# A change to a kernel

A Trainium2 kernel in raw Bass for eight cores. Each change is traced through the code before it is run; then its result is given, and at the end why.

## The inputs

From the reference program:

~~~python
kernel_name = 'mk_seq_postln_d1_jaxref_2048_7a1d29'
def setup_inputs(seed: int = 0):
    np.random.seed(seed)
    _w = jnp.asarray
    def _L0_attn_setup():
        import jax, jax.numpy as jnp
        import numpy as np
        B, T, D = (4, 2048, 2048)
        HS, NH, NG = (128, 16, 4)
        R = NH // NG
        key = jax.random.key(seed)
        ks = jax.random.split(key, 8)
        s = 0.02
        return {'x': jax.random.normal(ks[0], (B, T, D), dtype=jnp.float32), 'WQ': jax.random.normal(ks[1], (HS * NH, D), dtype=jnp.float32) * s, 'bQ': jax.random.normal(ks[2], (HS * NH,), dtype=jnp.float32) * s, 'WK': jax.random.normal(ks[3], (HS * NG, D), dtype=jnp.float32) * s, 'bK': jax.random.normal(ks[4], (HS * NG,), dtype=jnp.float32) * s, 'WV': jax.random.normal(ks[5], (HS * NG, D), dtype=jnp.float32) * s, 'bV': jax.random.normal(ks[6], (HS * NG,), dtype=jnp.float32) * s, 'proj': jax.random.normal(ks[7], (HS * NH, D), dtype=jnp.float32) * s}
    _L0_attn_in = _L0_attn_setup()
    def _L0_ffn_setup():
        import jax, jax.numpy as jnp
        import numpy as np
        B, S, H, I = (1, 64, 2048, 6144)
        def _quantized_matmul(x, w, scale):
            wq = w.astype(jnp.float8_e4m3fn).astype(x.dtype)
            y = jnp.einsum('bsi,io->bso', x, wq)
            return y * scale
        key = jax.random.key(seed)
        ks = jax.random.split(key, 7)
        return {'x': jax.random.normal(ks[0], (B, S, H), dtype=jnp.float32), 'gate_w': jax.random.normal(ks[1], (H, I), dtype=jnp.float32) * 0.02, 'up_w': jax.random.normal(ks[2], (H, I), dtype=jnp.float32) * 0.02, 'down_w': jax.random.normal(ks[3], (I, H), dtype=jnp.float32) * 0.02, 'gate_scale': jax.random.uniform(ks[4], (I,), dtype=jnp.float32, minval=0.5, maxval=1.5), 'up_scale': jax.random.uniform(ks[5], (I,), dtype=jnp.float32, minval=0.5, maxval=1.5), 'down_scale': jax.random.uniform(ks[6], (H,), dtype=jnp.float32, minval=0.5, maxval=1.5)}
    _L0_ffn_in = _L0_ffn_setup()
    _d = {
        "L0_attn_x": _L0_attn_in["x"],
        "L0_attn_WQ": _L0_attn_in["WQ"],
        "L0_attn_bQ": _L0_attn_in["bQ"],
        "L0_attn_WK": _L0_attn_in["WK"],
        "L0_attn_bK": _L0_attn_in["bK"],
        "L0_attn_WV": _L0_attn_in["WV"],
        "L0_attn_bV": _L0_attn_in["bV"],
        "L0_attn_proj": _L0_attn_in["proj"],
        "L0_ffn_gate_w": _L0_ffn_in["gate_w"],
        "L0_ffn_up_w": _L0_ffn_in["up_w"],
        "L0_ffn_down_w": _L0_ffn_in["down_w"],
        "L0_ffn_gate_scale": _L0_ffn_in["gate_scale"],
        "L0_ffn_up_scale": _L0_ffn_in["up_scale"],
        "L0_ffn_down_scale": _L0_ffn_in["down_scale"],
    }
    _x0 = _d["L0_attn_x"]
    _d["L0_attn_x"] = jax.random.normal(jax.random.fold_in(jax.random.key(seed), 1), (4, 2048, 2048), dtype=_x0.dtype)
    del _x0
    return _d
~~~

## The kernel

This version passes the check below. Parts that the changes do not touch are left out, as marked.

~~~python
import contextlib
import numpy as np
import ml_dtypes
import concourse.bass as bass
import concourse.mybir as mybir
from concourse.bass_utils import run_bass_kernel_spmd
from concourse.alu_op_type import AluOpType
AF = mybir.ActivationFunctionType
AX = mybir.AxisListType
F32 = mybir.dt.float32
BF16 = mybir.dt.bfloat16
I32 = mybir.dt.int32
ADD, SUB, MUL, MAXOP = AluOpType.add, AluOpType.subtract, AluOpType.mult, AluOpType.max
BAND, BOR = AluOpType.bitwise_and, AluOpType.bitwise_or
INV_SQRT_HS = 0.08838834764831845
B, T, D, I = 4, 2048, 2048, 6144
DC, IC, NQ, NTOK = D // 128, I // 128, 8, 1024
NCORES = 2 * B
CHUNKS = [[0, 3, 4, 7, 8, 11, 12, 15], [1, 2, 5, 6, 9, 10, 13, 14]]
EXT = [256 * (q + 1) for q in range(NQ)]
EXPBITS, HALFBIT = 0x7F800000, 0x00400000
SHIFT = float(2 ** 20)
MAGIC_MIN = 1.5 * 2.0 ** 14
PIECES = [(k, i, p) for i in range(2) for k in "gu" for p in range(2)]
NP_EARLY = len(PIECES)
STEP_P = []
# ... lines 27 to 33 left out
NPC = len(PIECES)
assert NPC == 288
ND_AT = [sum(1 for x in PIECES[:j + 1] if x[0] == "d") for j in range(NPC)]
PIECE = {x: j for j, x in enumerate(PIECES)}
NF0 = 42
SPILL = {x: j for j, x in enumerate((i, h) for i in range(IC) for h in range(2) if h or i >= NF0)}
NX = 96
KV_FIRST = {0: 0, 1: 16, 2: 64, 3: 80}
Q_FIRST = {0: 32, 1: 48}
SQN, XFN, WRN = 6, 4, 4
def phase_of(n):
    for sc, f in KV_FIRST.items():
        if f <= n < f + DC:
            return ("kv", sc, n - f)
    for h, f in Q_FIRST.items():
        if f <= n < f + DC:
            return ("q", h, n - f)
PHASES = [(0, "kv", 0, 0), (16, "kv", 1, 8), (32, "q", 0, 16), (48, "q", 1, 20), (64, "kv", 2, 24), (80, "kv", 3, 32)]
EVICT_AFTER = {f + DC - 1 + 5: (f, kind, k, e0) for f, kind, k, e0 in PHASES if f + DC - 1 + 5 < NX}
EVICT_END = PHASES[-1]
WQ_AT = {12 + (5 * w) // 4: w for w in range(DC)}
RND_A1 = {66: 1, 67: 1, 70: 1, 71: 1, 74: 1, 75: 1, 78: 1, 79: 1}
assert sum(RND_A1.values()) == NP_EARLY
NG = [(EXT[q] + 511) // 512 for q in range(NQ)]
GW = [[min(512, EXT[q] - 512 * g) for g in range(NG[q])] for q in range(NQ)]
G0 = [sum(NG[:q]) for q in range(NQ + 1)]
SCOL = [0, 512, 1024] + [0] * (NQ - 3)
GROUPS = [(q, g) for q in range(NQ) for g in range(NG[q])]
PROJ_AT = [0, 0, 2, 2, 0, 0, 0, 0]
SCORE_AT = [3, 4, 5, 6, 7, None, None, None]
def last_group(n):
    q, g = GROUPS[n]
    return g == NG[q] - 1
TURNS = [("p", *GROUPS[0]), ("p", *GROUPS[1])]
for _n, (_q, _g) in enumerate(GROUPS):
    if last_group(_n) and _q:
        TURNS.append(("z", _q - 1, -1))
    if _n + 2 < len(GROUPS):
        TURNS.append(("p", *GROUPS[_n + 2]))
TURNS.append(("z", NQ - 1, -1))
TURN = {x: j for j, x in enumerate(TURNS)}
def build_program():
    nc = bass.Bass("TRN2", target_bir_lowering=False)
    dram = lambda n, s, d, k="ExternalInput": nc.dram_tensor(n, s, d, kind=k).ap()
    x_seq_t = dram("x_seq_t", [D, T], F32)
    x_own_t = dram("x_own_t", [D, NTOK], F32)
    x_own = dram("x_own", [NQ, 128, D], F32)
# ... lines 81 to 100 left out
    BASE = 16512
    def at(n, kb, s, d):
        return nc.alloc_sbuf_tensor_at(n, s, d, offset=BASE + int(kb * 1024))
    def sem(n):
        return es.enter_context(nc.semaphore(n))
    BVI = at("BVI", 0, [128, 512], F32)
    QW = [at(f"QW{p}", 2 + 4 * p, [128, 1024], F32) for p in range(4)]
    QM = [at(f"QM{p}", 18 + 4 * p, [128, 1024], F32) for p in range(2)]
    WG = [at(f"WG{p}", 26 + 8 * p, [128, 2048], BF16) for p in range(2)]
    WU = [at(f"WU{p}", 30 + 8 * p, [128, 2048], BF16) for p in range(2)]
    KH = [at(f"KH{s}", 42 + 16 * s, [128, 2048], BF16) for s in range(4)]
    KL = [at(f"KL{s}", 46 + 16 * s, [128, 2048], BF16) for s in range(4)]
    VH = [at(f"VH{s}", 50 + 16 * s, [128, 2048], BF16) for s in range(4)]
    VL = [at(f"VL{s}", 54 + 16 * s, [128, 2048], BF16) for s in range(4)]
    WKR = [at(f"WKR{i}", 58 + 4 * i, [128, 512], F32) for i in range(WRN)]
    WVR = [at(f"WVR{i}", 60 + 4 * i, [128, 512], F32) for i in range(WRN)]
    WQH = at("WQH", 74, [128, DC * 512], BF16)
    WQL = at("WQL", 90, [128, DC * 512], BF16)
    WQX = [at("WQXa", 106, [128, 2048], F32), at("WQXb", 2, [128, 2048], F32)]
    WQT = at("WQT", 114, [128, 1024], F32)
    WQR = [at(f"WQR{i}", 118 + 2 * i, [128, 512], F32) for i in range(2)]
    QZ = at("QZ", 106, [128, 8 * 2 * 4 * 128], BF16)
    WKH = at("WKH", 122, [128, DC * 512], BF16)
    WKL = at("WKL", 138, [128, DC * 512], BF16)
    WVH = at("WVH", 154, [128, DC * 512], BF16)
    WVL = at("WVL", 170, [128, DC * 512], BF16)
    SQH = [at(f"SQH{i}", 186 + 2 * i, [128, 512], BF16) for i in range(SQN)]
    SQL = [at(f"SQL{i}", 187 + 2 * i, [128, 512], BF16) for i in range(SQN)]
    XF = [at(f"XF{i}", 198 + 2 * i, [128, 512], F32) for i in range(XFN)]
    PSH = at("PSH", 122, [128, 4 * D], BF16)
    PSL = at("PSL", 138, [128, 4 * D], BF16)
# ... lines 132 to 135 left out
    ZH = at("ZH", 180, [128, 512], BF16)
    ZL = at("ZL", 181, [128, 512], BF16)
    PT = [at(f"PT{i}", 182 + 2 * i, [128, 1024], BF16) for i in range(3)]
    MSK = [at(f"MSK{i}", 188 + i, [128, 512], BF16) for i in range(2)]
    PRJ = [at(f"PRJ{i}", (2, 10, 18, 198)[i], [128, D], F32) for i in range(4)]
    R = [at(f"R{i}", 154 + 8 * i, [128, D], F32) for i in range(2)]
    XNH = [at(f"XNH{i}", 170 + 8 * i, [128, D], BF16) for i in range(2)]
    XNL = [at(f"XNL{i}", 174 + 8 * i, [128, D], BF16) for i in range(2)]
    XO = [at(f"XO{i}", 190 + 8 * i, [128, D], F32) for i in range(2)]
    XT = [at(f"XT{i}", 42 + 32 * i, [128, 4, 2, DC, 128], BF16) for i in range(2)]
    GS = [at(f"GS{i}", 190 + 2 * i, [128, 512], F32) for i in range(2)]
    FF = [at(f"FF{i}", 194 + 2 * i, [128, 512], F32) for i in range(2)]
    FO = [at(f"FO{i}", 198 + 2 * i, [128, 1024], BF16) for i in range(2)]
    DO = [at(f"DO{i}", 202 + 2 * i, [128, 1024], BF16) for i in range(2)]
    F0 = [at(f"F0_{i}", 106 + 2 * i, [128, 1024], BF16) for i in range(NF0)]
    WD = [at(f"WD{i}", 2 + 4 * i, [128, 2048], BF16) for i in range(6)]
    DSC = at("DSC", 26, [128, D], F32)
    Y = [at(f"Y{i}", 42 + 8 * i, [128, D], F32) for i in range(4)]
    F0T = at("F0T", 106 + 2 * NF0, [128, 1024 * (IC - NF0)], BF16)
    F1 = [at(f"F1_{g}", (74 if g < 4 else 106) + 8 * g, [128, 4096], BF16) for g in range(12)]
    WDL = WD[0:2] + [at(f"WDL{i}", 106 + 4 * i, [128, 2048], BF16) for i in range(8)] + \
        [at(f"WDL{i}", 34 + 4 * (i - 8), [128, 2048], BF16) for i in range(8, 10)]
    TD = [at(f"TD{i}", 202 + 2 * i, [128, 512], F32) for i in range(2)]
    small = [BASE + 206 * 1024]
    def sm(n, cols, d=F32):
        t = nc.alloc_sbuf_tensor_at(n, [128, cols], d, offset=small[0])
        small[0] += -(-cols * (2 if d == BF16 else 4) // 32) * 32
        assert small[0] <= 229344
        return t
    IDB = sm("IDB", 128, BF16)
    GSC, USC = sm("GSC", IC), sm("USC", IC)
    BQR, BQ8, BQS, BK = sm("BQR", 16), sm("BQ8", 8), sm("BQS", 4), sm("BK", 4)
    NEGM = [sm(f"NEGM{i}", 1) for i in range(2)]
    RS = [sm(f"RS{i}", 4) for i in range(2)]
    RSUM = sm("RSUM", 1)
    RR = [sm(f"RR{i}", 1) for i in range(4)]
    STATS = sm("STATS", 96)
    MV, VE, SD, R0, T1, RSTD, NMR = [sm(n, 8) for n in ("MV", "VE", "SD", "R0", "T1", "RSTD", "NMR")]
    with contextlib.ExitStack() as st:
        PSA = st.enter_context(nc.psum_tensor("PSA", [128, 2048], F32))
        PSB = st.enter_context(nc.psum_tensor("PSB", [128, 2048], F32))
    with contextlib.ExitStack() as st:
        st.enter_context(nc.psum_tensor("PSA_again", [128, 2048], F32))
        TB = [st.enter_context(nc.psum_tensor(f"TB{i}", [128, 1024], BF16)) for i in range(4)]
    bank = [PSA[:, 512 * i:512 * (i + 1)] for i in range(4)] + [PSB[:, 512 * i:512 * (i + 1)] for i in range(4)]
# ... lines 181 to 191 left out
    s_wqa, s_wqr, s_wqh, s_wql = sem("wq_halved"), sem("wq_reduced"), sem("wq_hi"), sem("wq_lo")
    s_bk7, s_eh, s_el = sem("bank_summed"), sem("bank_hi"), sem("bank_lo")
    s_s, s_mx, s_ex, s_rr = sem("scores"), sem("max_ready"), sem("exp_done"), sem("rowsum_ready")
    s_ph, s_t, s_ev, s_pv = sem("p_split"), sem("pz_transposed"), sem("pzt_copied"), sem("pv_matmul")
    s_z, s_zh, s_zl = sem("z_scaled"), sem("z_hi"), sem("z_lo")
    s_pj = [sem(f"proj_in{p}") for p in range(4)]
    s_psh, s_psl = sem("proj_hi"), sem("proj_lo")
    s_xo = [sem(f"xo_in{p}") for p in range(2)]
    s_pm, s_ra, s_var, s_sd, s_rstd = sem("out_matmul"), sem("out_added"), sem("var_ready"), sem("std_ready"), sem("rstd_ready")
    s_nh, s_n1, s_nl = sem("xn_hi"), sem("xn_done"), sem("xn_lo")
    s_th = [sem(f"xn_hi_turned{p}") for p in range(2)]
# ... lines 203 to 207 left out
    s_gm, s_um, s_gs, s_f, s_fh, s_fl = sem("gate_matmul"), sem("up_matmul"), sem("silu_done"), sem("f_done"), sem("f_hi"), sem("f_lo")
# ... lines 209 to 213 left out
    def bank_done(e, f, kind, k, b):
        nb = 8 if kind == "kv" else 4
        if b == nb - 1:
            e.wait_ge(s_xd, f + DC)
        else:
            before = sum((7 if p[1] == "kv" else 3) for p in PHASES if p[0] < f)
            e.wait_ge(s_bk7, before + b + 1)
    def qz(q, hl, gg):
        o = ((q * 2 + hl) * 4 + gg) * 128
        return QZ[:, o:o + 128]
    def q_half(h, hl, oc):
        v = QZ[:].rearrange("p (q l g c) -> p q l g c", q=8, l=2, g=4)
        return v[:, 4 * h:4 * h + 4, hl, oc, :]
    def sy(e):
# ... lines 228 to 242 left out
        e.wait_ge(s_xd, NX - 4)
        for i in range(2):
            e.dma_start(out=MSK[i][:], in_=masks[i]).then_inc(s_msk, 16)
        e.wait_ge(s_psl, 4)
        e.dma_start(out=XO[1][:], in_=x_own[0]).then_inc(s_xo[1], 16)
        e.wait_ge(s_t, TURN["p", 7, 3] + 1)
        e.dma_start(out=XO[0][:], in_=x_own[1]).then_inc(s_xo[0], 16)
        for t in range(NQ):
            if t + 2 < NQ:
                e.wait_ge(s_ra, 4 * (t + 1))
                e.dma_start(out=XO[(t + 1) % 2][:], in_=x_own[t + 2]).then_inc(s_xo[(t + 1) % 2], 16)
            e.wait_ge(s_nh, t + 1)
            e.dma_start(out=XT[t // 4][:, t % 4, 0], in_=XNH[t % 2][:], transpose=True).then_inc(s_th[t % 2], 16)
            e.wait_ge(s_n1, t + 1)
            if t < 7:
                e.dma_start(out=sc_x1[t], in_=R[t % 2][:]).then_inc(s_x1o[t % 2], 16)
            e.wait_ge(s_nl, t + 1)
            e.dma_start(out=XT[t // 4][:, t % 4, 1], in_=XNL[t % 2][:], transpose=True).then_inc(s_tl[t % 2], 16)
        e.dma_start(out=sc_x1[7], in_=R[1][:]).then_inc(s_x1o[1], 16)
        for (i, h), m in SPILL.items():
            e.wait_ge(s_fl, 2 * i + h + 1)
            e.dma_start(out=sc_f[h, i], in_=FO[m % 2][:]).then_inc(s_fo[m % 2], 16)
            if i == 46 and h == 1:
# ... lines 266 to 268 left out
                for dk in range(6):
                    e.dma_start(out=WD[dk][:], in_=sc_d[dk]).then_inc(s_wd[dk], 16)
                e.wait_ge(s_um, 2 * 47)
                e.dma_start(out=DSC[:], in_=dscb).then_inc(s_ds, 16)
        for m in range(2):
            e.wait_ge(s_fo[m], 16 * (len(SPILL) // 2))
        e.dma_start(out=F0T[:].rearrange("p (i c) -> p i c", c=1024),
                    in_=sc_f[0, NF0:IC].rearrange("i p c -> p i c")).then_inc(s_f0, 16)
        for dk in range(6, 86):
            h, c, g = dk // 48, dk // 12 % 4, dk % 12
# ... lines 279 to 292 left out
                e.dma_start(out=WDL[dk - 62][:], in_=sc_d[dk - 26]).then_inc(s_wl3, 16)
        y_out(e, 1)
        e.wait_ge(s_yo, 16 * 11)
    def f1_load(e, g):
        e.dma_start(out=F1[g][:].rearrange("p (i c) -> p i c", c=1024),
                    in_=sc_f[1, 4 * g:4 * g + 4].rearrange("i p c -> p i c")).then_inc(s_f1[g], 16)
    def y_out(e, h):
        for t in range(4):
            if h and t == 3:
                for c in range(4):
                    sl = slice(c * 512, (c + 1) * 512)
                    e.wait_ge(s_yn, 8 + c)
                    e.dma_start(out=y[7][:, sl], in_=Y[3][:, sl]).then_inc(s_yo, 16)
            else:
                e.wait_ge(s_yn, 4 * h + t + 1)
                e.dma_start(out=y[4 * h + t], in_=Y[t][:]).then_inc(s_yo, 16)
    def gp(e):
# ... lines 310 to 316 left out
        def load(j):
            k, i, p = PIECES[j]
            src = {"g": wgate, "u": wup, "d": wdown}[k]
            e.dma_start(out=QW[j % 4][:], in_=src[i][:, p * 1024:(p + 1) * 1024]).then_inc(s_qw[j % 4], 16)
        e.wait_ge(s_wqa, DC)
        for j in range(4):
            load(j)
        for j in range(NP_EARLY):
            e.wait_ge(s_qd, j + 1)
            if j + 4 < NP_EARLY:
                load(j + 4)
        for r in range(4):
            for gg in range(4):
                src = proj[(gg + 4 * r) * 128:(gg + 4 * r + 1) * 128, :]
                if r == 0:
                    if gg == 3:
                        e.wait_ge(s_xl, NX)
                    e.dma_start(out=PRJ[gg][:], in_=src).then_inc(s_pj[gg], 16)
                else:
                    e.wait_ge(s_pj[gg], 16 * r)
                    e.dma_start(out=PRJ[gg][:], in_=src, accum_op=ADD).then_inc(s_pj[gg], 16)
        e.wait_ge(s_psl, 4)
        for j in range(NP_EARLY, NP_EARLY + 4):
            load(j)
        for j in range(NP_EARLY, NPC):
# ... lines 342 to 348 left out
    def ac(e):
        nv = [0]
        def shift(n, last):
            for j in range(nv[0], min(nv[0] + n, last)):
                e.wait_ge(s_qw[j % 4], 16 * (j // 4 + 1))
                if j >= 2:
                    e.wait_ge(s_qd, j - 1)
                e.activation(QM[j % 2][:], QW[j % 4][:], AF.Copy, bias=0.0, scale=SHIFT).then_inc(s_qv, 1)
            nv[0] = min(nv[0] + n, last)
        e.dma_start(out=XF[0][:], in_=x_seq_t[0:128, 0:512]).then_inc(s_xf[0], 16)
        e.wait_ge(s_zero, 1)
        e.activation(SD[:, 0:1], R0[:, 0:1], AF.Copy)
        for dst, src in ((IDB, eyeb), (BQR, bq), (BK, bk), (GSC, gsc), (USC, usc), (BVI, bvb)):
            e.dma_start(out=dst[:], in_=src).then_inc(s_const, 16)
        def evict_hi(f, kind, k, e0):
            if kind == "kv":
                for b in range(8):
                    bank_done(e, f, kind, k, b)
                    if b < 4:
                        e.activation(KH[k][:, b * 512:(b + 1) * 512], bank[b], AF.Identity,
                                     bias=BK[:, b:b + 1], scale=1.0).then_inc(s_eh, 1)
                    else:
                        e.activation(VH[k][:, (b - 4) * 512:(b - 3) * 512], bank[b], AF.Copy).then_inc(s_eh, 1)
            else:
                if k == 0:
                    e.wait_ge(s_bqs, 1)
                for oc in range(4):
                    bank_done(e, f, kind, k, oc)
                    e.activation(q_half(k, 0, oc), bank[4 * k + oc].rearrange("p (a b) -> p a b", b=128),
                                 AF.Identity, bias=BQS[:, oc:oc + 1], scale=1.0).then_inc(s_eh, 1)
        for n in range(NX):
            if n < DC and n:
                e.wait_ge(s_wr[n % WRN], 32 * (n // WRN + 1) - (16 if n % WRN == 0 else 0))
                e.activation(WKH[:, n * 512:(n + 1) * 512], WKR[n % WRN][:], AF.Copy)
                e.activation(WVH[:, n * 512:(n + 1) * 512], WVR[n % WRN][:], AF.Copy).then_inc(s_wh, 1)
            e.wait_ge(s_xf[n % XFN], 16 * (n // XFN + 1))
            if n >= SQN:
                e.wait_ge(s_xd, n - SQN + 1)
            e.activation(SQH[n % SQN][:], XF[n % XFN][:], AF.Copy).then_inc(s_xh, 1)
            if n == 0:
                e.wait_ge(s_wv0, 16)
                e.activation(WVH[:, 0:512], WVR[0][:], AF.Copy).then_inc(s_wh, 1)
            if n - 1 in WQ_AT:
                w = WQ_AT[n - 1]
                e.wait_ge(s_wqr, w + 1)
                e.activation(WQH[:, w * 512:(w + 1) * 512], WQR[w % 2][:], AF.Copy).then_inc(s_wqh, 1)
            if n in EVICT_AFTER:
                e.wait_ge(s_const, 96)
                evict_hi(*EVICT_AFTER[n])
            if n == 64:
                shift(1, NP_EARLY)
            if n in RND_A1:
                shift(1, NP_EARLY)
        evict_hi(*EVICT_END)
        def expo(q, g):
            if g == 0:
                e.wait_ge(s_mx, q + 1)
                if q >= 2:
                    e.wait_ge(s_ph, G0[q - 1])
                    e.wait_ge(s_rr, q - 1)
            w = GW[q][g]
            o = SCOL[q] + g * 512
            e.activation(P32[q % 2][:, g * 512:g * 512 + w], PSA[:, o:o + w], AF.Exp, bias=NEGM[q % 2][:],
                         scale=1.0, accum_out=RS[q % 2][:, g:g + 1]).then_inc(s_ex, 1)
        def pt_copy(q, g):
            n, j, w = G0[q] + g, TURN["p", q, g], GW[q][g]
            e.wait_ge(s_t, j + 1)
            if n >= 3:
                e.wait_ge(s_pv, n - 2)
            e.activation(PT[n % 3][:, 0:2 * w], TB[j % 2][:, 0:2 * w], AF.Copy).then_inc(s_ev, 1)
        def zt_copy(q):
            j = TURN["z", q, -1]
            e.wait_ge(s_t, j + 1)
            e.activation(QZ[:, q * 1024:(q + 1) * 1024], TB[j % 2][:], AF.Copy).then_inc(s_ev, 1)
        expo(0, 0)
        expo(1, 0)
        pt_copy(0, 0)
# ... lines 426 to 428 left out
        for q in range(NQ):
            x = SCORE_AT[q]
            for g in range(NG[q]):
                n = G0[q] + g
                if last_group(n) and q:
                    zt_copy(q - 1)
                if n + 2 < len(GROUPS):
                    pt_copy(*GROUPS[n + 2])
                if g == 0:
                    for gg in range(sum(PROJ_AT[:q]), sum(PROJ_AT[:q + 1])):
                        e.wait_ge(s_pj[gg], 64)
                        e.activation(PSH[:, gg * D:(gg + 1) * D], PRJ[gg][:], AF.Copy).then_inc(s_psh, 1)
                if x:
                    for k in range(NG[x]) if last_group(n) else ():
                        if k >= min(g, NG[x]):
                            expo(x, k)
                    if not last_group(n) and g < NG[x]:
                        expo(x, g)
            e.wait_ge(s_z, q + 1)
            e.activation(ZH[:], Z32[:], AF.Copy).then_inc(s_zh, 1)
        zt_copy(7)
        def norm(t):
            rs, nm = RSTD[:, t % 2:t % 2 + 1], NMR[:, t % 2:t % 2 + 1]
            e.wait_ge(s_rstd, t + 1)
            if t >= 2:
                e.wait_ge(s_th[t % 2], 16 * (t // 2))
            e.activation(XNH[t % 2][:], R[t % 2][:], AF.Identity, bias=nm, scale=rs).then_inc(s_nh, 1)
            e.activation(R[t % 2][:], R[t % 2][:], AF.Identity, bias=nm, scale=rs).then_inc(s_n1, 1)
# ... lines 457 to 459 left out
            norm(t)
        def silu(k):
            i, h = k // 2, k % 2
            e.wait_ge(s_gm, k + 1)
            if k >= 2:
                e.wait_ge(s_f, k - 1)
            e.activation(GS[h][:], bank[4 * (i % 2) + h], AF.Silu, scale=GSC[:, i:i + 1]).then_inc(s_gs, 1)
        def f_hi(k):
            i, h = k // 2, k % 2
            e.wait_ge(s_f, k + 1)
            m = SPILL.get((i, h))
            if m is not None and m >= 2:
                e.wait_ge(s_fo[m % 2], 16 * (m // 2))
            if k == 48:
                e.wait_ge(s_x1o[0], 64)
                e.wait_ge(s_x1o[1], 64)
            e.activation(f_slot(i, h)[:, 0:512], FF[h][:], AF.Copy).then_inc(s_fh, 1)
        e.wait_ge(s_psl, 4)
        shift(1, NPC)
        for i in range(IC + 1):
# ... lines 480 to 497 left out
    def f_slot(i, h):
        m = SPILL.get((i, h))
        return F0[i] if m is None else FO[m % 2]
    def dv(e):
        nr = [0]
        def rnd(n):
            for j in range(nr[0], nr[0] + n):
# ... lines 505 to 513 left out
                else:
                    out = (WG if k == "g" else WU)[i % 2][:, p * 1024:(p + 1) * 1024]
                    if i >= 2:
                        e.wait_ge(s_gm if k == "g" else s_um, 2 * (i - 1))
                e.tensor_scalar(mi, mi, EXPBITS, HALFBIT, BAND, BOR)
                e.drain()
                e.scalar_tensor_tensor(w[:], m[:], MAGIC_MIN, w[:], MAXOP, SUB)
# ... lines 521 to 523 left out
        def evict_lo(f, kind, k, e0):
            if kind == "kv":
                for b in range(8):
                    e.wait_ge(s_eh, e0 + b + 1)
                    if b < 4:
                        e.scalar_tensor_tensor(KL[k][:, b * 512:(b + 1) * 512], bank[b], BK[:, b:b + 1],
                                               KH[k][:, b * 512:(b + 1) * 512], ADD, SUB).then_inc(s_el, 1)
                    else:
                        o = (b - 4) * 512
                        e.tensor_tensor(VL[k][:, o:o + 512], bank[b], VH[k][:, o:o + 512], SUB).then_inc(s_el, 1)
            else:
                for oc in range(4):
                    e.wait_ge(s_eh, e0 + oc + 1)
                    e.scalar_tensor_tensor(q_half(k, 1, oc), bank[4 * k + oc].rearrange("p (a b) -> p a b", b=128),
                                           BQS[:, oc:oc + 1], q_half(k, 0, oc), ADD, SUB).then_inc(s_el, 1)
        def wq_lo(w):
            e.wait_ge(s_wqh, w + 1)
            e.tensor_tensor(WQL[:, w * 512:(w + 1) * 512], WQR[w % 2][:], WQH[:, w * 512:(w + 1) * 512], SUB
                            ).then_inc(s_wql, 1)
        e.memset(R0[:], 0.0).then_inc(s_zero, 1)
        for n in range(NX):
# ... lines 545 to 574 left out
            if n == 8:
# ... lines 576 to 578 left out
                e.drain()
                e.tensor_tensor(BQS[:], BQ8[:, 0:4], BQ8[:, 4:8], ADD).then_inc(s_bqs, 1)
                e.drain()
            if n in EVICT_AFTER:
# ... lines 583 to 586 left out
        def rowmax(q):
            e.wait_ge(s_s, q + 1)
            if q >= 2:
                e.wait_ge(s_ex, G0[q - 1])
            e.tensor_reduce(NEGM[q % 2][:], PSA[:, SCOL[q]:SCOL[q] + EXT[q]], AX.X, MAXOP, negate=True
                            ).then_inc(s_mx, 1)
        def p_split(q, first, end):
            for g in range(first, min(end, NG[q])):
                sl = slice(g * 512, g * 512 + GW[q][g])
                e.wait_ge(s_ex, G0[q] + g + 1)
                if q >= 2:
                    e.wait_ge(s_t, TURN["p", q - 2, min(g, NG[q - 2] - 1)] + 1)
                ph, pl = PHh[q % 2], PLl[q % 2]
                e.tensor_copy(ph[:, sl], P32[q % 2][:, sl])
                e.drain()
                e.tensor_tensor(pl[:, sl], P32[q % 2][:, sl], ph[:, sl], SUB).then_inc(s_ph, 1)
            if end < NG[q]:
                return
            e.tensor_reduce(RSUM[:], RS[q % 2][:, 0:NG[q]], AX.X, ADD)
            e.drain()
            e.reciprocal(RR[q % 4][:], RSUM[:])
            e.drain()
            e.tensor_single_scalar(RR[q % 4][:], RR[q % 4][:], INV_SQRT_HS, MUL).then_inc(s_rr, 1)
            e.drain()
        def proj_lo(gg):
            e.wait_ge(s_psh, gg + 1)
            sl = slice(gg * D, (gg + 1) * D)
            e.tensor_tensor(PSL[:, sl], PRJ[gg][:], PSH[:, sl], SUB).then_inc(s_psl, 1)
        rowmax(0)
        rowmax(1)
        p_split(0, 0, 4)
        rowmax(2)
        p_split(1, 0, 4)
        for q in range(NQ):
            for gg in range(sum(PROJ_AT[:q]), sum(PROJ_AT[:q + 1])):
                proj_lo(gg)
# ... lines 623 to 626 left out
            if q + 2 < NQ and NG[q + 2] > 3:
                p_split(q + 2, 3, 4)
            e.wait_ge(s_pv, G0[q + 1])
            if q:
                e.wait_ge(s_zh, q)
                e.wait_ge(s_zl, q)
            e.scalar_tensor_tensor(Z32[:], z_bank(q), RR[q % 4][:], BVI[:], MUL, ADD).then_inc(s_z, 1)
            e.drain()
            e.wait_ge(s_zh, q + 1)
            e.tensor_tensor(ZL[:], Z32[:], ZH[:], SUB).then_inc(s_zl, 1)
        def newton(c, done):
            cc = slice(c, c + 1)
# ... lines 639 to 649 left out
        def xn_lo(t):
            e.wait_ge(s_n1, t + 1)
            if t >= 2:
                e.wait_ge(s_tl[t % 2], 16 * (t // 2))
            e.tensor_tensor(XNL[t % 2][:], R[t % 2][:], XNH[t % 2][:], SUB).then_inc(s_nl, 1)
        for t in range(NQ):
            e.wait_ge(s_xo[(t + 1) % 2], 16 * (t // 2 + 1))
            if t >= 2:
                e.wait_ge(s_x1o[t % 2], 16 * (t // 2))
            for c in range(4):
                sl = slice(c * 512, (c + 1) * 512)
                e.wait_ge(s_pm, 4 * t + c + 1)
                e.tensor_tensor(R[t % 2][:, sl], bank[c], XO[(t + 1) % 2][:, sl], ADD).then_inc(s_ra, 1)
                e.drain()
                e.bn_stats(STATS[:, 6 * c:6 * c + 6], R[t % 2][:, sl])
                if c == 2 and t:
# ... lines 666 to 668 left out
            e.drain()
            e.tensor_single_scalar(VE[:, t % 2:t % 2 + 1], MV[:, 1:2], 1e-5, ADD).then_inc(s_var, 1)
            e.wait_ge(s_sd, t + 1)
            e.drain()
            newton(t % 2, s_rstd)
        xn_lo(7)
        for i in range(IC + 1):
            if i:
                for k in (2 * i - 2, 2 * i - 1):
                    h = k % 2
                    e.wait_ge(s_um, k + 1)
                    e.wait_ge(s_gs, k + 1)
                    if k >= 2:
                        e.wait_ge(s_fh, k - 1)
# ... lines 683 to 721 left out
    def d_bank(c):
        return 4 * (c % 2)
    def z_bank(q):
        return PSB[:, 1024 + 512 * (q % 2):1536 + 512 * (q % 2)]
    def pe(e):
        for n in range(NX):
# ... lines 728 to 738 left out
            if kind == "kv":
# ... lines 740 to 751 left out
                for ss in range(4):
# ... lines 753 to 758 left out
                    if ss == 3:
                        mm.then_inc(s_xd, 1)
                    elif sp:
                        mm.then_inc(s_bk7, 1)
            else:
                for oc in range(4):
# ... lines 765 to 771 left out
                    if oc == 3:
                        mm.then_inc(s_xd, 1)
                    elif sp:
                        mm.then_inc(s_bk7, 1)
        def scores(q):
            if q == 0:
                e.wait_ge(s_el, 36)
                e.wait_ge(s_const, 96)
                e.wait_ge(s_msk, 32)
            if q >= 3:
                e.wait_ge(s_ex, G0[2] if q == 3 else G0[q])
            for g in range(NG[q]):
                w, o = GW[q][g], SCOL[q] + 512 * g
                out = PSA[:, o:o + w]
                last = g == NG[q] - 1
                if q == 0:
                    e.wait_ge(s_el, 36)
                for oc in range(4):
                    kh, kl = KH[g][:, oc * 512:oc * 512 + w], KL[g][:, oc * 512:oc * 512 + w]
                    e.matmul(out, qz(q, 0, oc), kh, start=oc == 0, stop=False)
                    e.matmul(out, qz(q, 0, oc), kl, start=False, stop=False)
                    mm = e.matmul(out, qz(q, 1, oc), kh, start=False, stop=oc == 3 and not last)
                if last:
                    e.matmul(out, IDB[:], MSK[q % 2][:, 0:w], start=False, stop=True).then_inc(s_s, 1)
        def turn_free(j):
            if j >= 2:
                e.wait_ge(s_ev, j - 1)
        def p_transpose(q, g):
            n, j, w = G0[q] + g, TURN["p", q, g], GW[q][g]
            e.wait_ge(s_ph, n + 1)
            if n == 0:
                e.wait_ge(s_el, 40)
            turn_free(j)
            tb = TB[j % 2]
            for k, src in enumerate((PHh[q % 2], PLl[q % 2])):
                for b in range(w // 128):
                    mm = e.transpose(tb[:, k * w + b * 128:k * w + (b + 1) * 128],
                                     src[:, g * 512 + b * 128:g * 512 + (b + 1) * 128], IDB[:])
            mm.then_inc(s_t, 1)
        def values(q, g):
            n, w = G0[q] + g, GW[q][g]
            e.wait_ge(s_ev, TURN["p", q, g] + 1)
            if g == 0 and q >= 2:
                e.wait_ge(s_z, q - 1)
            nj = w // 128
            out = z_bank(q)
            for j in range(nj):
                ph, pl = PT[n % 3][:, j * 128:(j + 1) * 128], PT[n % 3][:, w + j * 128:w + (j + 1) * 128]
                vh, vl = VH[g][:, j * 512:(j + 1) * 512], VL[g][:, j * 512:(j + 1) * 512]
                e.matmul(out, ph, vh, start=g == 0 and j == 0, stop=False)
                e.matmul(out, ph, vl, start=False, stop=False)
                mm = e.matmul(out, pl, vh, start=False, stop=g == NG[q] - 1 and j == nj - 1)
            mm.then_inc(s_pv, 1)
        def z_transpose(q):
            j = TURN["z", q, -1]
            e.wait_ge(s_zl, q + 1)
            turn_free(j)
            tb = TB[j % 2]
            for k, src in enumerate((ZH, ZL)):
                for gg in range(4):
                    mm = e.transpose(tb[:, (k * 4 + gg) * 128:(k * 4 + gg + 1) * 128],
                                     src[:, gg * 128:(gg + 1) * 128], IDB[:])
            mm.then_inc(s_t, 1)
        scores(0)
        scores(1)
        scores(2)
        p_transpose(0, 0)
        p_transpose(1, 0)
        for n, (q, g) in enumerate(GROUPS):
            if last_group(n) and q:
                z_transpose(q - 1)
            values(q, g)
            if n + 2 < len(GROUPS):
                p_transpose(*GROUPS[n + 2])
            if g == 0 and SCORE_AT[q]:
                scores(SCORE_AT[q])
        def project(t, cols):
            e.wait_ge(s_ev, TURN["z", t, -1] + 1)
            if t == 0:
                e.wait_ge(s_psl, 4)
                e.wait_ge(s_ex, G0[8])
            for c in cols:
                if t:
                    e.wait_ge(s_ra, 4 * (t - 1) + c + 1)
                for gg in range(4):
                    zh, zl = qz(t, 0, gg), qz(t, 1, gg)
                    o = gg * D + c * 512
                    e.matmul(bank[c], zh, PSH[:, o:o + 512], start=gg == 0, stop=False)
                    e.matmul(bank[c], zh, PSL[:, o:o + 512], start=False, stop=False)
                    mm = e.matmul(bank[c], zl, PSH[:, o:o + 512], start=False, stop=gg == 3)
                mm.then_inc(s_pm, 1)
        for t in range(NQ):
            project(t, [0])
            if t == 0:
                z_transpose(7)
            project(t, [1, 2, 3])
        def gate_up(i, k, halves):
            wt = (WG, WU)[k][i % 2]
            e.wait_ge(s_qd, PIECE["gu"[k], i, 1] + 1)
            b = [bank[4 * (i % 2) + 2 * k + h].rearrange("p (a b) -> p a b", b=128) for h in range(2)]
            for h in halves:
                if i == 0:
                    e.wait_ge(s_ra, 28 + 2 * k + h + 1)
                    for p in range(2):
                        e.wait_ge(s_th[p], 32 * (h + 1))
                        e.wait_ge(s_tl[p], 32 * (h + 1))
                elif i == 1:
                    e.wait_ge(s_ev, len(TURNS))
                    e.wait_ge(s_z, NQ)
                elif i >= 2:
                    e.wait_ge((s_gs, s_f)[k], 2 * (i - 2) + h + 1)
            for d in range(DC):
                w = wt[:, d * 128:(d + 1) * 128]
                for h in halves:
                    e.matmul(b[h], w, XT[h][:, :, 0, d, :], start=d == 0, stop=False)
                    mm = e.matmul(b[h], w, XT[h][:, :, 1, d, :], start=False, stop=d == DC - 1)
                    if d == DC - 1:
                        mm.then_inc((s_gm, s_um)[k], 1)
        gate_up(0, 0, [0])
        gate_up(0, 1, [0])
        gate_up(0, 0, [1])
        gate_up(0, 1, [1])
        for i in range(1, IC):
            gate_up(i, 0, [0, 1])
            gate_up(i, 1, [0, 1])
        def last_chunk(b0):
            for t in range(4):
                for i in range(IC):
                    g, ii = i // 4, i % 4
                    if t == 0 and ii == 0:
                        if g < 2:
                            e.wait_ge(s_wd[g], 16 * 15)
                        elif g == 2:
                            e.wait_ge(s_wl3, 160)
                    w = WDL[g][:, ii * 512:(ii + 1) * 512]
                    o = ii * 1024 + t * 128
                    e.matmul(bank[b0 + t], F1[g][:, o:o + 128], w, start=i == 0, stop=False)
                    mm = e.matmul(bank[b0 + t], F1[g][:, o + 512:o + 640], w, start=False, stop=i == IC - 1)
                mm.then_inc(s_dt, 1)
        for h in range(2):
            for c in range(4):
# ... lines 913 to 955 left out
    def by_column(w):
        return w.reshape(DC, 128, IC, 128).transpose(2, 1, 0, 3).reshape(IC, 128, 2048)
# ... lines 958 to 979 left out
    for core in range(NCORES):
# ... lines 981 to 990 left out
def assemble_output(results):
    Y = np.zeros((B, T, D), dtype=np.float32)
    for core, res in enumerate(results):
        b, m = core // 2, core % 2
        yc = np.asarray(res["y"]).reshape(NQ, 128, D)
        for lq, j in enumerate(CHUNKS[m]):
            Y[b, j * 128:(j + 1) * 128] = yc[lq]
    return Y
# ... lines 999 to 1015 left out
~~~

## The check

Each version is built for the chip and then run in the instruction-level simulator with its race detector on. The run must end, and the outputs must be finite and agree with the reference within bounds. A version can fail by a data race, a semaphore race, a deadlock, NaN or inf, wrong values, a read of memory that it has not written, or a refusal by the build. The simulator fills memory that was never written with NaN and refuses most reads of bytes that still belong to an earlier tile. The race detector takes semaphore waits and drains, with what follows from them, as order. Queue order serves between TensorE's matmuls and transposes, except in the row-tile case below; on another engine it does not order a compute instruction's write after an earlier compute instruction's read, whatever the distance. It also counts as data races, when nothing orders them, two engines on one PSUM bank and 32-partition quadrant, reads included; two matmuls from different row tiles of one tiling mode into one bank and quadrant; and two Pool instructions in which different Q7 cores both read or both write the same 16 partitions, the cores being counted from each operand's start partition. A wait on an engine's compute instruction covers its earlier compute instructions. Most reads of SBUF or PSUM bytes last written under another tensor's name are refused, padding included.

## Change 1, to the kernel above

~~~diff
--- before.py
+++ after.py
@@ -1,4 +1,5 @@
 import contextlib
+import itertools
 import numpy as np
 import ml_dtypes
 import concourse.bass as bass
@@ -52,7 +53,7 @@
 EVICT_AFTER = {f + DC - 1 + 5: (f, kind, k, e0) for f, kind, k, e0 in PHASES if f + DC - 1 + 5 < NX}
 EVICT_END = PHASES[-1]
 WQ_AT = {12 + (5 * w) // 4: w for w in range(DC)}
-RND_A1 = {66: 1, 67: 1, 70: 1, 71: 1, 74: 1, 75: 1, 78: 1, 79: 1}
+RND_A1 = {41: 1, 44: 1, 47: 1, 50: 1, 55: 1, 58: 1, 61: 1, 64: 1}
 assert sum(RND_A1.values()) == NP_EARLY
 NG = [(EXT[q] + 511) // 512 for q in range(NQ)]
 GW = [[min(512, EXT[q] - 512 * g) for g in range(NG[q])] for q in range(NQ)]
@@ -64,14 +65,9 @@
 def last_group(n):
     q, g = GROUPS[n]
     return g == NG[q] - 1
-TURNS = [("p", *GROUPS[0]), ("p", *GROUPS[1])]
-for _n, (_q, _g) in enumerate(GROUPS):
-    if last_group(_n) and _q:
-        TURNS.append(("z", _q - 1, -1))
-    if _n + 2 < len(GROUPS):
-        TURNS.append(("p", *GROUPS[_n + 2]))
-TURNS.append(("z", NQ - 1, -1))
-TURN = {x: j for j, x in enumerate(TURNS)}
+XO_AT = [(0, 0), (1, 0), (2, 0), (3, 0), (4, 0), (3, 1), (4, 1), (3, 2)]
+def gu_at(i, h):
+    return 1 + (i + 2 * h if i < 2 else 2 * i + h)
 def build_program():
     nc = bass.Bass("TRN2", target_bir_lowering=False)
     dram = lambda n, s, d, k="ExternalInput": nc.dram_tensor(n, s, d, kind=k).ap()
@@ -141,7 +137,7 @@
     R = [at(f"R{i}", 154 + 8 * i, [128, D], F32) for i in range(2)]
     XNH = [at(f"XNH{i}", 170 + 8 * i, [128, D], BF16) for i in range(2)]
     XNL = [at(f"XNL{i}", 174 + 8 * i, [128, D], BF16) for i in range(2)]
-    XO = [at(f"XO{i}", 190 + 8 * i, [128, D], F32) for i in range(2)]
+    XO = [at(f"XO{i}", (2, 10, 18, 198, 190)[i], [128, D], F32) for i in range(5)]
     XT = [at(f"XT{i}", 42 + 32 * i, [128, 4, 2, DC, 128], BF16) for i in range(2)]
     GS = [at(f"GS{i}", 190 + 2 * i, [128, 512], F32) for i in range(2)]
     FF = [at(f"FF{i}", 194 + 2 * i, [128, 512], F32) for i in range(2)]
@@ -192,11 +188,11 @@
     s_wqa, s_wqr, s_wqh, s_wql = sem("wq_halved"), sem("wq_reduced"), sem("wq_hi"), sem("wq_lo")
     s_bk7, s_eh, s_el = sem("bank_summed"), sem("bank_hi"), sem("bank_lo")
     s_s, s_mx, s_ex, s_rr = sem("scores"), sem("max_ready"), sem("exp_done"), sem("rowsum_ready")
-    s_ph, s_t, s_ev, s_pv = sem("p_split"), sem("pz_transposed"), sem("pzt_copied"), sem("pv_matmul")
-    s_z, s_zh, s_zl = sem("z_scaled"), sem("z_hi"), sem("z_lo")
+    s_ph, s_t, s_ev, s_pv = sem("p_split"), sem("p_transposed"), sem("pt_copied"), sem("pv_matmul")
+    s_z, s_zh, s_zl, s_zd = sem("z_scaled"), sem("z_hi"), sem("z_lo"), sem("z_turned")
     s_pj = [sem(f"proj_in{p}") for p in range(4)]
     s_psh, s_psl = sem("proj_hi"), sem("proj_lo")
-    s_xo = [sem(f"xo_in{p}") for p in range(2)]
+    s_xo = [sem(f"xo_in{p}") for p in range(5)]
     s_pm, s_ra, s_var, s_sd, s_rstd = sem("out_matmul"), sem("out_added"), sem("var_ready"), sem("std_ready"), sem("rstd_ready")
     s_nh, s_n1, s_nl = sem("xn_hi"), sem("xn_done"), sem("xn_lo")
     s_th = [sem(f"xn_hi_turned{p}") for p in range(2)]
@@ -243,14 +239,19 @@
         e.wait_ge(s_xd, NX - 4)
         for i in range(2):
             e.dma_start(out=MSK[i][:], in_=masks[i]).then_inc(s_msk, 16)
-        e.wait_ge(s_psl, 4)
-        e.dma_start(out=XO[1][:], in_=x_own[0]).then_inc(s_xo[1], 16)
-        e.wait_ge(s_t, TURN["p", 7, 3] + 1)
-        e.dma_start(out=XO[0][:], in_=x_own[1]).then_inc(s_xo[0], 16)
+        for q in range(NQ):
+            z_turn(e, q)
+            if q == 1:
+                xo_load(e, 0, s_psl, 1)
+                xo_load(e, 1, s_psl, 2)
+            if q == 2:
+                xo_load(e, 2, s_psl, 3)
+                xo_load(e, 3, s_psl, 4)
+            if q == 6:
+                xo_load(e, 4, s_t, len(GROUPS))
         for t in range(NQ):
-            if t + 2 < NQ:
-                e.wait_ge(s_ra, 4 * (t + 1))
-                e.dma_start(out=XO[(t + 1) % 2][:], in_=x_own[t + 2]).then_inc(s_xo[(t + 1) % 2], 16)
+            if 3 <= t < 6:
+                xo_load(e, t + 2, s_ra, 4 * (t + 1))
             e.wait_ge(s_nh, t + 1)
             e.dma_start(out=XT[t // 4][:, t % 4, 0], in_=XNH[t % 2][:], transpose=True).then_inc(s_th[t % 2], 16)
             e.wait_ge(s_n1, t + 1)
@@ -293,6 +294,16 @@
                 e.dma_start(out=WDL[dk - 62][:], in_=sc_d[dk - 26]).then_inc(s_wl3, 16)
         y_out(e, 1)
         e.wait_ge(s_yo, 16 * 11)
+    def z_turn(e, q):
+        e.wait_ge(s_zl, q + 1)
+        for hl, src in enumerate((ZH, ZL)):
+            o = (q * 2 + hl) * 512
+            e.dma_start(out=QZ[:, o:o + 512].rearrange("p (j c) -> p j c", c=128), in_=src[:], transpose=True
+                        ).then_inc(s_zd, 16)
+    def xo_load(e, t, free, n):
+        e.wait_ge(free, n)
+        b = XO_AT[t][0]
+        e.dma_start(out=XO[b][:], in_=x_own[t]).then_inc(s_xo[b], 16)
     def f1_load(e, g):
         e.dma_start(out=F1[g][:].rearrange("p (i c) -> p i c", c=1024),
                     in_=sc_f[1, 4 * g:4 * g + 4].rearrange("i p c -> p i c")).then_inc(s_f1[g], 16)
@@ -325,8 +336,8 @@
             e.wait_ge(s_qd, j + 1)
             if j + 4 < NP_EARLY:
                 load(j + 4)
-        for r in range(4):
-            for gg in range(4):
+        for group in ((0, 1, 2), (3,)):
+            for r, gg in itertools.product(range(4), group):
                 src = proj[(gg + 4 * r) * 128:(gg + 4 * r + 1) * 128, :]
                 if r == 0:
                     if gg == 3:
@@ -335,7 +346,7 @@
                 else:
                     e.wait_ge(s_pj[gg], 16 * r)
                     e.dma_start(out=PRJ[gg][:], in_=src, accum_op=ADD).then_inc(s_pj[gg], 16)
-        e.wait_ge(s_psl, 4)
+        e.wait_ge(s_ra, 12)
         for j in range(NP_EARLY, NP_EARLY + 4):
             load(j)
         for j in range(NP_EARLY, NPC):
@@ -395,7 +406,7 @@
             if n in EVICT_AFTER:
                 e.wait_ge(s_const, 96)
                 evict_hi(*EVICT_AFTER[n])
-            if n == 64:
+            if n == 38:
                 shift(1, NP_EARLY)
             if n in RND_A1:
                 shift(1, NP_EARLY)
@@ -411,15 +422,11 @@
             e.activation(P32[q % 2][:, g * 512:g * 512 + w], PSA[:, o:o + w], AF.Exp, bias=NEGM[q % 2][:],
                          scale=1.0, accum_out=RS[q % 2][:, g:g + 1]).then_inc(s_ex, 1)
         def pt_copy(q, g):
-            n, j, w = G0[q] + g, TURN["p", q, g], GW[q][g]
-            e.wait_ge(s_t, j + 1)
+            n, w = G0[q] + g, GW[q][g]
+            e.wait_ge(s_t, n + 1)
             if n >= 3:
                 e.wait_ge(s_pv, n - 2)
-            e.activation(PT[n % 3][:, 0:2 * w], TB[j % 2][:, 0:2 * w], AF.Copy).then_inc(s_ev, 1)
-        def zt_copy(q):
-            j = TURN["z", q, -1]
-            e.wait_ge(s_t, j + 1)
-            e.activation(QZ[:, q * 1024:(q + 1) * 1024], TB[j % 2][:], AF.Copy).then_inc(s_ev, 1)
+            e.activation(PT[n % 3][:, 0:2 * w], TB[n % 2][:, 0:2 * w], AF.Copy).then_inc(s_ev, 1)
         expo(0, 0)
         expo(1, 0)
         pt_copy(0, 0)
@@ -430,8 +437,6 @@
             x = SCORE_AT[q]
             for g in range(NG[q]):
                 n = G0[q] + g
-                if last_group(n) and q:
-                    zt_copy(q - 1)
                 if n + 2 < len(GROUPS):
                     pt_copy(*GROUPS[n + 2])
                 if g == 0:
@@ -445,8 +450,9 @@
                     if not last_group(n) and g < NG[x]:
                         expo(x, g)
             e.wait_ge(s_z, q + 1)
+            if q:
+                e.wait_ge(s_zd, 32 * q)
             e.activation(ZH[:], Z32[:], AF.Copy).then_inc(s_zh, 1)
-        zt_copy(7)
         def norm(t):
             rs, nm = RSTD[:, t % 2:t % 2 + 1], NMR[:, t % 2:t % 2 + 1]
             e.wait_ge(s_rstd, t + 1)
@@ -460,7 +466,7 @@
             norm(t)
         def silu(k):
             i, h = k // 2, k % 2
-            e.wait_ge(s_gm, k + 1)
+            e.wait_ge(s_gm, gu_at(i, h))
             if k >= 2:
                 e.wait_ge(s_f, k - 1)
             e.activation(GS[h][:], bank[4 * (i % 2) + h], AF.Silu, scale=GSC[:, i:i + 1]).then_inc(s_gs, 1)
@@ -514,7 +520,7 @@
                 else:
                     out = (WG if k == "g" else WU)[i % 2][:, p * 1024:(p + 1) * 1024]
                     if i >= 2:
-                        e.wait_ge(s_gm if k == "g" else s_um, 2 * (i - 1))
+                        e.wait_ge(s_gm if k == "g" else s_um, gu_at(i - 2, 1))
                 e.tensor_scalar(mi, mi, EXPBITS, HALFBIT, BAND, BOR)
                 e.drain()
                 e.scalar_tensor_tensor(w[:], m[:], MAGIC_MIN, w[:], MAXOP, SUB)
@@ -595,7 +601,7 @@
                 sl = slice(g * 512, g * 512 + GW[q][g])
                 e.wait_ge(s_ex, G0[q] + g + 1)
                 if q >= 2:
-                    e.wait_ge(s_t, TURN["p", q - 2, min(g, NG[q - 2] - 1)] + 1)
+                    e.wait_ge(s_t, G0[q - 2] + min(g, NG[q - 2] - 1) + 1)
                 ph, pl = PHh[q % 2], PLl[q % 2]
                 e.tensor_copy(ph[:, sl], P32[q % 2][:, sl])
                 e.drain()
@@ -615,8 +621,8 @@
         rowmax(0)
         rowmax(1)
         p_split(0, 0, 4)
+        p_split(1, 0, 4)
         rowmax(2)
-        p_split(1, 0, 4)
         for q in range(NQ):
             for gg in range(sum(PROJ_AT[:q]), sum(PROJ_AT[:q + 1])):
                 proj_lo(gg)
@@ -653,13 +659,14 @@
                 e.wait_ge(s_tl[t % 2], 16 * (t // 2))
             e.tensor_tensor(XNL[t % 2][:], R[t % 2][:], XNH[t % 2][:], SUB).then_inc(s_nl, 1)
         for t in range(NQ):
-            e.wait_ge(s_xo[(t + 1) % 2], 16 * (t // 2 + 1))
+            xb, xn = XO_AT[t]
+            e.wait_ge(s_xo[xb], 16 * (xn + 1))
             if t >= 2:
                 e.wait_ge(s_x1o[t % 2], 16 * (t // 2))
             for c in range(4):
                 sl = slice(c * 512, (c + 1) * 512)
                 e.wait_ge(s_pm, 4 * t + c + 1)
-                e.tensor_tensor(R[t % 2][:, sl], bank[c], XO[(t + 1) % 2][:, sl], ADD).then_inc(s_ra, 1)
+                e.tensor_tensor(R[t % 2][:, sl], bank[c], XO[xb][:, sl], ADD).then_inc(s_ra, 1)
                 e.drain()
                 e.bn_stats(STATS[:, 6 * c:6 * c + 6], R[t % 2][:, sl])
                 if c == 2 and t:
@@ -676,7 +683,7 @@
             if i:
                 for k in (2 * i - 2, 2 * i - 1):
                     h = k % 2
-                    e.wait_ge(s_um, k + 1)
+                    e.wait_ge(s_um, gu_at(i - 1, h))
                     e.wait_ge(s_gs, k + 1)
                     if k >= 2:
                         e.wait_ge(s_fh, k - 1)
@@ -778,9 +785,11 @@
                 e.wait_ge(s_el, 36)
                 e.wait_ge(s_const, 96)
                 e.wait_ge(s_msk, 32)
-            if q >= 3:
-                e.wait_ge(s_ex, G0[2] if q == 3 else G0[q])
             for g in range(NG[q]):
+                if q == 3:
+                    e.wait_ge(s_ex, g + 1)
+                elif q > 3:
+                    e.wait_ge(s_ex, G0[q - 1] + min(g, NG[q - 1] - 1) + 1)
                 w, o = GW[q][g], SCOL[q] + 512 * g
                 out = PSA[:, o:o + w]
                 last = g == NG[q] - 1
@@ -793,16 +802,14 @@
                     mm = e.matmul(out, qz(q, 1, oc), kh, start=False, stop=oc == 3 and not last)
                 if last:
                     e.matmul(out, IDB[:], MSK[q % 2][:, 0:w], start=False, stop=True).then_inc(s_s, 1)
-        def turn_free(j):
-            if j >= 2:
-                e.wait_ge(s_ev, j - 1)
         def p_transpose(q, g):
-            n, j, w = G0[q] + g, TURN["p", q, g], GW[q][g]
+            n, w = G0[q] + g, GW[q][g]
             e.wait_ge(s_ph, n + 1)
             if n == 0:
                 e.wait_ge(s_el, 40)
-            turn_free(j)
-            tb = TB[j % 2]
+            if n >= 2:
+                e.wait_ge(s_ev, n - 1)
+            tb = TB[n % 2]
             for k, src in enumerate((PHh[q % 2], PLl[q % 2])):
                 for b in range(w // 128):
                     mm = e.transpose(tb[:, k * w + b * 128:k * w + (b + 1) * 128],
@@ -810,7 +817,7 @@
             mm.then_inc(s_t, 1)
         def values(q, g):
             n, w = G0[q] + g, GW[q][g]
-            e.wait_ge(s_ev, TURN["p", q, g] + 1)
+            e.wait_ge(s_ev, n + 1)
             if g == 0 and q >= 2:
                 e.wait_ge(s_z, q - 1)
             nj = w // 128
@@ -822,31 +829,19 @@
                 e.matmul(out, ph, vl, start=False, stop=False)
                 mm = e.matmul(out, pl, vh, start=False, stop=g == NG[q] - 1 and j == nj - 1)
             mm.then_inc(s_pv, 1)
-        def z_transpose(q):
-            j = TURN["z", q, -1]
-            e.wait_ge(s_zl, q + 1)
-            turn_free(j)
-            tb = TB[j % 2]
-            for k, src in enumerate((ZH, ZL)):
-                for gg in range(4):
-                    mm = e.transpose(tb[:, (k * 4 + gg) * 128:(k * 4 + gg + 1) * 128],
-                                     src[:, gg * 128:(gg + 1) * 128], IDB[:])
-            mm.then_inc(s_t, 1)
         scores(0)
         scores(1)
         scores(2)
         p_transpose(0, 0)
         p_transpose(1, 0)
         for n, (q, g) in enumerate(GROUPS):
-            if last_group(n) and q:
-                z_transpose(q - 1)
             values(q, g)
             if n + 2 < len(GROUPS):
                 p_transpose(*GROUPS[n + 2])
             if g == 0 and SCORE_AT[q]:
                 scores(SCORE_AT[q])
         def project(t, cols):
-            e.wait_ge(s_ev, TURN["z", t, -1] + 1)
+            e.wait_ge(s_zd, 32 * (t + 1))
             if t == 0:
                 e.wait_ge(s_psl, 4)
                 e.wait_ge(s_ex, G0[8])
@@ -861,10 +856,7 @@
                     mm = e.matmul(bank[c], zl, PSH[:, o:o + 512], start=False, stop=gg == 3)
                 mm.then_inc(s_pm, 1)
         for t in range(NQ):
-            project(t, [0])
-            if t == 0:
-                z_transpose(7)
-            project(t, [1, 2, 3])
+            project(t, range(4))
         def gate_up(i, k, halves):
             wt = (WG, WU)[k][i % 2]
             e.wait_ge(s_qd, PIECE["gu"[k], i, 1] + 1)
@@ -876,7 +868,7 @@
                         e.wait_ge(s_th[p], 32 * (h + 1))
                         e.wait_ge(s_tl[p], 32 * (h + 1))
                 elif i == 1:
-                    e.wait_ge(s_ev, len(TURNS))
+                    e.wait_ge(s_ev, len(GROUPS))
                     e.wait_ge(s_z, NQ)
                 elif i >= 2:
                     e.wait_ge((s_gs, s_f)[k], 2 * (i - 2) + h + 1)
@@ -887,11 +879,9 @@
                     mm = e.matmul(b[h], w, XT[h][:, :, 1, d, :], start=False, stop=d == DC - 1)
                     if d == DC - 1:
                         mm.then_inc((s_gm, s_um)[k], 1)
-        gate_up(0, 0, [0])
-        gate_up(0, 1, [0])
-        gate_up(0, 0, [1])
-        gate_up(0, 1, [1])
-        for i in range(1, IC):
+        for h, i, k in itertools.product(range(2), range(2), range(2)):
+            gate_up(i, k, [h])
+        for i in range(2, IC):
             gate_up(i, 0, [0, 1])
             gate_up(i, 1, [0, 1])
         def last_chunk(b0):
~~~

### Trace

1. The hunks, in order.
 - `itertools` is imported. `RND_A1` moves to n = 41..64.
 - `TURNS` goes. `XO_AT` and `gu_at` come.
 - XO becomes five 8 KiB tiles at 2, 10, 18, 198, 190 KiB; `s_xo` has five semaphores and `s_zd` is new.
 - SP: `z_turn` DMA transposes ZH, ZL into QZ; `xo_load` fills XO.
 - Pool: PRJ order is 0..2 then 3; late QW loads wait `s_ra` 12.
 - ScalarE: first shift at n = 38; `zt_copy` removed; the ZH write waits `s_zd`; silu uses `gu_at`.
 - VectorE: `gu_at` in rnd and f; `s_t` counts groups; `rowmax(2)` follows `p_split(1)`; the adds read `XO[xb]`.
 - PE: per-group `s_ex` waits; TB by n%2; `z_transpose` removed; `project` waits `s_zd`; gate_up reordered for i < 2.

2. Early rounding. ScalarE shifts pieces 0..7 at n = 38, 41, 44, 47, 50, 55, 58, 61; the call at 64 is capped by `last`. Shift 2 at n = 44 waits `s_qd` 1 and shift 7 at n = 61 waits `s_qd` 6. The loop of VectorE that calls rnd is partly left out. If it follows `RND_A1`, piece 0 is rounded at 41 and piece 5 at 58, each before the shift that needs it. QW loads still wait `e.wait_ge(s_wqa, DC)`, so WQXb at 2 KiB is free. No cycle appears.

3. PRJ. For group (0,1,2), r runs outside gg, and each accumulate waits `s_pj[gg]` 16*r. PRJ[3] keeps its `s_xl` NX wait over the XF bytes. Every `s_pj` still ends at 64, and PRJ[0..2] overwrite QW and QM only after `s_qd` 8. That closes.

4. XO against PRJ. `xo_load(e, 0, s_psl, 1)` overwrites PRJ[0] after `proj_lo(0)`, which itself waited `s_psh` 1; tiles 1..3 take `s_psl` 2, 3, 4. XO[4] at 190 waits `s_t` 20, the same last P transpose (7,3) as the old wait. Reuse: tile 5 into XO[3] waits `s_ra` 16 (tile 3 read), tile 6 into XO[4] waits 20 (tile 4), tile 7 into XO[3] waits 24 (tile 5). QW and QM at 2..26 KiB return after `s_ra` 12, when tiles 0, 1, 2 have been read; the late shift needs `s_qw[0]` 48, so QM inherits that. Each read waits 16*(xn+1): 16, 32, 48 for XO[3]. Ordered.

5. Can SP stall everything? After `z_turn(1)` it waits `s_psl` 2, produced at VectorE's q = 2 start. That needs ZL of q = 1 and PSH, neither needing a later turn. At q = 6 it waits `s_t` 20: p_transpose(7,3) needs `s_ev` 18 and `s_ph` 20, neither needing turn 7. No cycle.

6. The turn's layout. For q = 0, hl = 1, o = 512, and `qz(0,1,gg)` starts at (1*4+gg)*128 = 512 + 128*gg: the same bytes. ZH is [128, 512] bf16, the output [128, 4, 128]; the issue is from SP, one of the two engines (SP / ACT) that the Trainium skill's DMA page allows for transposes, and the XT transposes are on the same stream. Q's bytes for that q are dead by then: `s_zl` follows `s_pv`, which follows the exponentials of those scores.

7. `s_zd` arithmetic. Each q adds 32. ZH(q) waits 32*q, and turn q waits `s_zl` q+1, which follows ZH(q). So turn q starts only when all earlier turns landed, and 32*(t+1) in `project` can be met by one set of increments only. ZL(q) by VectorE comes after `s_zh` q+1, hence after that wait too. ZH and ZL reuse inside the loop is ordered.

8. scores. scores(3) occupies banks 0 and 1; g = 0 waits `s_ex` 1 and g = 1 waits 2, one per expo(0,0), expo(1,0). scores(4), g = 2 waits G0[3]+2 = 6, all of q = 3 and so q = 2's banks 2, 3 as well. Each row maximum precedes its first exponential. `rowmax(2)` later on VectorE only needs `s_s` 3 and `s_ex` 1. TB[n%2] is guarded by `s_ev` n-1. These close.

9. gate_up. Completions of `s_gm` are (0,0)=1, (1,0)=2, (0,1)=3, (1,1)=4, and i = 2 gives 5, 6; `gu_at` yields the same. rnd for i = 2 waits 3, for i = 3 waits 4. Banks 4..7 for i = 1 wait `s_ev` 20 and `s_z` 8. Consistent.

10. What went with `z_transpose(7)` and `zt_copy(7)`? Formerly PE read ZH(7) and ZL(7) right after the first column of `project(0)`, and ScalarE executed `zt_copy(7)` before any `norm`, after waiting for that transpose. Now the readers are SP's two DMAs of `z_turn(e, 7)`. Who overwrites the bytes? ZH is 180..181 KiB, ZL 181..182. `XNH[1]` is at 170 + 8 = 178 KiB, 2048 bf16 = 4 KiB: 178..182. It covers both tiles.

11. Is norm(1), which writes XNH[1] on ScalarE, ordered after those reads? It waits `s_rstd` 2; the `s_th` wait exists only for t >= 2. `s_rstd` 2 comes from VectorE's tile 1, which waits `s_pm` 5..8, `s_xo[1]` 16 (loaded after turn 1), `s_sd` 2 (from ScalarE itself) and, at most for xn_lo(0), `s_n1` 1; `s_x1o` is waited for only from t = 2. `s_pm` 8 is project(1), whose turn wait is `s_zd` 64, landed with turn 1. Turn 7 is signalled by `s_zd` reaching 256, awaited only by `project(7)`. ScalarE's own last wait on it is 32*7 = 224, which covers turns 0..6.

12. Could a left-out line close it? newton and the loop head around norm are partly left out, but `s_zd` is a new name, so no unchanged line waits on it. Other SP signals do not serve: `s_th`, `s_tl` and `s_x1o` enter ScalarE's and VectorE's chains only from tile 2 on. SP issues tile 0's transpose after turn 7, but the DMA page of the Trainium skill says that DMAs on one queue are not ordered in completion, and nothing before norm(1) waits on it. The reads of ZH and ZL by turn 7 and the write of XNH[1] are unordered.

13. Weighing. Rounding, XO reuse, scores and gate_up close by their counts. The one fault is in SBUF at 180..182 KiB: a DMA read beside a ScalarE write, with no wait between. In time the read probably finishes first, so values could be right, but the detector counts waits, not times. A data race is the forecast.

Verdict before the run: it fails with a data race (chance of passing: 6 in 100).

### Result

The version failed with a data race.

~~~text
RaceCondition: Single-core race (core 0)
WRITE(XNH1_129) without proper synchronization with prior op READ(ZH_115) that updates z_turned to 240, but this WRITE only waited on z_turned >= 224. The prior op is SDMA packets on HWDGE queue of SP (qSPDynamicHW) engines 0,1,2,3,4,5,6,7,8,9,10,11,12,13,14,15 (#147 on engine 0).
Prior Instruction I-20259 :  SP DmaTransposeAnt out=[dt.bfloat16@QZ_85_set+7168:[[8192, 128], [128, 4], [1, 128]]] in=[dt.bfloat16@ZH_115_set:[[512, 128], [1, 512]]] tile_src_rows=16 tile_src_cols=128  update:S[z_turned]+=16
Current Instruction I-17808 : ACT Activation out=[dt.bfloat16@XNH1_129_set:[[2048, 128], [1, 2048]]] in=[dt.float32@R1_127_set:[[2048, 128], [1, 2048]], dt.float32@NMR_248_set+1:[[8, 128], [1, 1]], dt.float32@RSTD_247_set+1:[[8, 128], [1, 1]], 0] func=ActivationFunctionType.Identity  update:S[xn_hi]++1
~~~

## Trying a fix

Steps 10 and 11 found this: ZH_115 read at QZ+7168 is the hi transpose of `z_turn(e, 7)`, ending at 240; XNH1_129 is `norm(1)`'s write, whose engine waited only to 224. ZL's read ends at 256, so the writer needs `s_zd` 256.

~~~diff
--- before.py
+++ after.py
@@ -459,4 +459,6 @@
             if t >= 2:
                 e.wait_ge(s_th[t % 2], 16 * (t // 2))
+            if t == 1:
+                e.wait_ge(s_zd, 32 * NQ)
             e.activation(XNH[t % 2][:], R[t % 2][:], AF.Identity, bias=nm, scale=rs).then_inc(s_nh, 1)
             e.activation(R[t % 2][:], R[t % 2][:], AF.Identity, bias=nm, scale=rs).then_inc(s_n1, 1)
~~~

The count 256 is the total of all sixteen turn DMAs, so both reads precede XNH[1]'s first write, and later ScalarE writes there inherit it. No cycle is visible: turn 7 needs only `s_zl` 8 and earlier SP waits, all before `norm(1)`. The remaining risk is a second fault behind this one, in the moved XO tiles, the early rounding or the left-out loop lines; the printed counts close. Chance of passing: 85 in 100.

The patched version passed the check.

The run confirms that the count of 256 closes the reported race and that the new wait brings no deadlock; the patched version was not run on a chip. The patch cures the fault and keeps all of the change. It gives up the overlap of `norm(1)` and ScalarE's later work with an unfinished turn 7. The same wait before the first `norm` would also serve, but would hold `norm(0)` too.

## Why change 1 failed

The deciding rule is the check's: between an SP DMA and a ScalarE write only semaphore waits and drains, with what follows from them, give order. The Trainium skill's DMA page agrees that completion semaphores are the ordering available. Before the change, `zt_copy(7)` waited `s_t` for the PE reads of ZH and ZL ahead of every `norm`. A chip has the same missing order and could turn overwritten bytes into QZ; whether the timing ever allows it was not run.

The trace in hindsight. The forecast was right, and steps 10 and 11 decided it. Step 2 rested on a VectorE loop partly left out, and step 12 on omitted lines around `norm`; the message bears out step 12, since it finds no wait beyond the one inside the loop. The patched version's pass settles for the checker the doubts on early rounding, SP stalls, XO reuse, the QZ layout and the `gu_at` counts.

To carry over. When a PE transpose and its copy are replaced by a DMA, list the later writers of the source tile's bytes under every overlapping name, and check that each is ordered, by its own wait or through a chain of waits, after the full count of the DMAs that read those bytes, the last pass of the loop included. The count that guards reuse inside the loop does not cover that last pass.
